# A change to a kernel

A Trainium2 kernel in Tile. Each change is traced through the code before it is run; then its result is given, and at the end why.

## The inputs

From the reference program:

~~~python
kernel_name = 'mk_adaln_d2_jaxref_r4_f5d11f'
~~~

The reference program's inputs, by name, type and shape:

~~~text
L0_attn_x: float32 [8, 512, 256]
L0_attn_norm_w: float32 [256]
L0_attn_Wq: float32 [256, 256]
L0_attn_Wk: float32 [256, 256]
L0_attn_Wv: float32 [256, 256]
L0_attn_Wqf: float32 [16, 16]
L0_attn_Wkf: float32 [16, 16]
L0_attn_Wout: float32 [512, 256]
L0_ffn_W_r: float32 [256, 256]
L0_ffn_W_k: float32 [256, 256]
L0_ffn_W_v: float32 [256, 256]
L0_ffn_mu_r: float32 [256]
L0_ffn_mu_k: float32 [256]
L0_c: float32 [8, 256]
L0_wmod: float32 [256, 1536]
L1_attn_w_qkv: float32 [256, 768]
L1_attn_w_proj: float32 [256, 256]
L1_attn_b_proj: float32 [256]
L1_ffn_w1_w: float32 [1024, 256]
L1_ffn_w1_s: float32 [1024]
L1_ffn_w2_w: float32 [1024, 256]
L1_ffn_w2_s: float32 [1024]
L1_ffn_h1_w: float32 [1024, 1024]
L1_ffn_h1_s: float32 [1024]
L1_ffn_h2_w: float32 [1024, 1024]
L1_ffn_h2_s: float32 [1024]
L1_ffn_w3_w: float32 [256, 1024]
L1_ffn_w3_s: float32 [256]
L1_c: float32 [8, 256]
L1_wmod: float32 [256, 1536]
~~~

## The kernel

This version passes the check below. Parts that the changes do not touch are left out, as marked.

~~~python
from contextlib import ExitStack
import concourse.bass as bass
import concourse.tile as tile
from concourse import mybir
from concourse.masks import make_identity
from concourse._compat import with_exitstack
FP = mybir.dt.float32
BF = mybir.dt.bfloat16
FR = mybir.dt.float32r
I32 = mybir.dt.int32
AF = mybir.ActivationFunctionType
ALU = mybir.AluOpType
AX = mybir.AxisListType
PSUM = bass.MemoryType.PSUM
P = 128
B, T, D = 8, 512, 256
H, HD = 16, 16
NTB = T // P
NC = D // P
NG = 4
DH = 1024
NF = DH // P
WIN = 64
BIG = 3.0e38
def bcast(ap, shape, axis):
    return ap.unsqueeze(axis).to_broadcast(list(shape))
@with_exitstack
def adaln_two_layers_kernel(ctx: ExitStack, tc: tile.TileContext, t, out):
    nc = tc.nc
    const = ctx.enter_context(tc.tile_pool(name="const", bufs=1))
    def load(pool, name, shape, src, eng=None):
        dst = pool.tile(list(shape), FP, name=name, tag=name)
        (eng or nc.sync).dma_start(out=dst, in_=src)
        return dst
    ini = ExitStack()
    ipool = ini.enter_context(tc.tile_pool(name="ini", bufs=1, side="right"))
# ... lines 37 to 42 left out
    ident = const.tile([P, P], FP, name="ident", tag="ident")
    make_identity(nc, ident)
    eps5 = const.tile([P, 1], FP, name="eps5", tag="eps5")
    nc.vector.memset(eps5, 1e-5)
    eps6 = const.tile([P, 1], FP, name="eps6", tag="eps6")
    nc.vector.memset(eps6, 1e-6)
    one = const.tile([P, 1], FP, name="one", tag="one")
    nc.vector.memset(one, 1.0)
    half = const.tile([P, 2], FP, name="half", tag="half")
# ... lines 52 to 55 left out
    mod = ipool.tile([B, 6, D], FP, name="mod", tag="mod")
    dram = ctx.enter_context(tc.tile_pool(name="dram", bufs=1, space=bass.MemoryType.DRAM))
    mod_dram = dram.tile([B, 6, D], FP, name="mod_dram", tag="mod_dram")
    modf = const.tile([P, 6, NC, B], FP, name="modf", tag="modf")
    with tc.tile_pool(name="ps_ini", bufs=4, space=PSUM) as psi:
        def clamp(dst, src):
            neg = ipool.tile([B, D], FP, name="neg", tag="neg", bufs=2)
            sgn = ipool.tile([B, D], FP, name="sgn", tag="sgn", bufs=2)
            val = ipool.tile([B, D], FP, name="val", tag="val", bufs=2)
            nc.vector.tensor_copy(val, src)
            nc.vector.tensor_scalar(neg, val, -1.0, 0.25, ALU.mult, ALU.max)
            nc.vector.tensor_tensor(neg, neg, val, ALU.max)
            nc.vector.tensor_scalar(sgn, val, 0.0, 2.0, ALU.is_ge, ALU.mult)
            nc.vector.scalar_tensor_tensor(dst, sgn, -1.0, neg, ALU.add, ALU.mult)
        sT = []
        for layer in range(2):
            s = ipool.tile([P, NC, B], FP, name=f"s{layer}", tag=f"s{layer}")
            nc.scalar.activation(s, c_sb[layer], AF.Silu)
            sT.append(s)
        def rows(layer, v):
            ps = psi.tile([P, 512], FP, name="psi", tag="psi")
            for k in range(NC):
                nc.tensor.matmul(
                    ps[:B, :D],
                    sT[layer][:, k, :],
                    wm_sb[layer][:, k, v * D : (v + 1) * D],
                    start=(k == 0),
                    stop=(k == NC - 1),
                )
            return ps[:B, :D]
# ... lines 86 to 89 left out
        psf = psi.tile([P, 512], FP, name="psf", tag="psf", bufs=1)
# ... lines 91 to 105 left out
    x_mid = dram.tile([B, T, D], FP, name="x_mid", tag="x_mid")
    def layernorm(pool, x, bufs=2):
        st = pool.tile([P, NTB, 6], FP, name="st", tag="st", bufs=2)
        mv = pool.tile([P, NTB, 2], FP, name="mv", tag="mv", bufs=2)
        sd = pool.tile([P, NTB], FP, name="sd", tag="sd", bufs=2)
        rstd = pool.tile([P, NTB], FP, name="rstd", tag="rstd", bufs=2)
        xn = pool.tile([P, NTB, D], FP, name="xn", tag="xn", bufs=bufs)
# ... lines 113 to 122 left out
    def transposed(psum, src, put):
        for c in range(NC):
            ps = psum.tile([P, T], FP, name="mm", tag="mm")
            for j in range(NTB):
                nc.tensor.transpose(ps[:, j * P : (j + 1) * P], src[:, j, c * P : (c + 1) * P], ident)
            put(c, ps)
    def project(psum, w, col, src):
        ps = psum.tile([P, T], FP, name="mm", tag="mm")
        n = w.shape[1]
        for k in range(n):
            nc.tensor.matmul(
                ps, w[:, k, col : col + P], src[:, k, :T], start=(k == 0), stop=(k == n - 1)
            )
        return ps
    def project_rows(psum, src, w, put, col=0):
        n = w.shape[1]
        for j in range(0, NTB, 2):
            ps = psum.tile([P, 2, D], FP, name="mm", tag="mm")
# ... lines 141 to 150 left out
    def mod_rows(pool, b, first, n, bufs=2):
        bc = pool.tile([P, n, D], FP, name="bc", tag="bc", bufs=bufs)
        nc.sync.dma_start(out=bc, in_=mod_dram[b, first : first + n, :].partition_broadcast(P))
        return bc
    with ExitStack() as lctx:
        wp = lctx.enter_context(tc.tile_pool(name="w0", bufs=1))
        tok = lctx.enter_context(tc.tile_pool(name="tok0", bufs=1))
        fm = lctx.enter_context(tc.tile_pool(name="fm0", bufs=1))
        atp = lctx.enter_context(tc.tile_pool(name="at0", bufs=2))
        sc = lctx.enter_context(tc.tile_pool(name="sc0", bufs=3, space=PSUM))
        mm = lctx.enter_context(tc.tile_pool(name="mm0", bufs=2, space=PSUM))
        only0 = ExitStack()
        rp = only0.enter_context(tc.tile_pool(name="only0", bufs=1, side="right"))
        def weight(name, n=NC, cols=D):
            return load(rp, name, [P, n, cols], t[name].rearrange("(k p) n -> p k n", p=P))
        wqkv0 = wp.tile([P, NC, 3 * D], FP, name="wqkv", tag="wqkv")
# ... lines 167 to 179 left out
        wqk = wp.tile([P, P], FP, name="wqk", tag="wqk")
        wT = [rp.tile([P, P], FP, name=f"wT{i}", tag=f"wT{i}") for i in range(2)]
        ps = mm.tile([P, T], FP, name="mm", tag="mm")
# ... lines 183 to 187 left out
        wmask = rp.tile([P, 2, P], FP, name="wmask", tag="wmask")
# ... lines 189 to 200 left out
        hot = wp.tile([P, 2], FP, name="hot", tag="hot")
        for e in range(2):
            nc.vector.tensor_reduce(hot[:, e : e + 1], ident[:, 16 * (1 - e) :: 32], AX.X, ALU.add)
        hot2 = wp.tile([P, 2], FP, name="hot2", tag="hot2")
        nc.vector.tensor_scalar(hot2, hot, 2.0, None, ALU.mult)
        maxima = wp.tile([P, 8, P + 16], FP, name="maxima", tag="maxima")
        nc.gpsimd.memset(maxima, 0.0)
        vones = [wp.tile([P, NTB, H, 32], FP, name=f"vo{i}", tag=f"vo{i}") for i in range(2)]
        vswap = [rp.tile([P, NTB, H // 2, 32], FP, name=f"vs{i}", tag=f"vs{i}") for i in range(2)]
# ... lines 210 to 213 left out
        def when(time, what):
            plan.append((min(time, END0) + STEP0 * max(time - END0, 0.0), len(plan), what))
        def when1(time, what):
            slow = min(max(time, 0.0), END1)
            plan.append((20 * B + 0.6 + slow + STEP1 * (time - slow), len(plan), what))
        xs0, hTs, ready, ats, aws, sums, rows = {}, {}, {}, {}, {}, {}, {}
        def root(held, var, add):
            held["r"] = tok.tile([P, NTB], FP, name="rr", tag="rr", bufs=4)
            nc.scalar.activation(held["r"], var, AF.Ln, bias=add)
            nc.scalar.activation(held["r"], held["r"], AF.Exp, scale=-0.5)
        def better(held, var, add):
            r, v = held["r"], tok.tile([P, NTB], FP, name="rt", tag="rt", bufs=2)
            nc.vector.scalar_tensor_tensor(v, var, add, r, ALU.add, ALU.mult)
            nc.vector.tensor_tensor(v, v, r, ALU.mult)
            nc.vector.tensor_scalar(v, v, -0.5, 1.5, ALU.mult, ALU.add)
            nc.vector.tensor_tensor(r, r, v, ALU.mult)
        def normed(when, x, first, at_root, last, name, by_act=True):
            held = {}
            def stats(j):
                if j == 0:
                    held["st"] = tok.tile([P, NTB, 6], FP, name="st", tag="st", bufs=2)
                    held["mv"] = tok.tile([P, NTB, 2], FP, name="mv", tag="mv", bufs=2)
                nc.vector.bn_stats(held["st"][:, j, :], x()[:, j, :])
                nc.vector.bn_aggr(held["mv"][:, j, :], held["st"][:, j, :])
            def spread():
                better(held, held["mv"][:, :, 1], 1e-5)
                off = held["off"] = tok.tile([P, NTB], FP, name="off", tag="off", bufs=2)
                nc.vector.scalar_tensor_tensor(off, held["mv"][:, :, 0], -1.0, held["r"], ALU.mult, ALU.mult)
            def norm(j):
                if j == 0:
                    held["x"] = tok.tile([P, NTB, D], FP, name=name, tag=name)
                dst, src = held["x"][:, j, :], x()[:, j, :]
                r, off = held["r"][:, j : j + 1], held["off"][:, j : j + 1]
                if by_act:
                    nc.scalar.activation(dst, src, AF.Identity, bias=off, scale=r)
                else:
                    nc.vector.tensor_scalar(dst, src, r, off, ALU.mult, ALU.add)
# ... lines 251 to 256 left out
        def prepare(b):
            t0 = 20 * b
            held = {}
            def fetch():
                xs0[b] = tok.tile([P, NTB, D], FP, name="x", tag="x", bufs=4)
                nc.sync.dma_start(out=xs0[b], in_=t["L0_attn_x"][b].rearrange("(j p) d -> p j d", p=P))
                held["bc"] = mod_rows(rp, b, 0, 3, 1)
# ... lines 264 to 273 left out
            def modulated(i):
                h, x = ln["x"], xs0[b]
                if i < 2:
                    nc.gpsimd.tensor_tensor(h, h, row(i), (ALU.mult, ALU.add)[i])
                elif i == 2:
                    nc.gpsimd.tensor_tensor(h, h, row(2), ALU.mult)
                else:
                    nc.gpsimd.tensor_tensor(x, x, h, ALU.add)
            for i, at in enumerate((-16.5, -15.8, -11.9, -11.2)):
                when(t0 + at, lambda i=i: modulated(i))
            rms = {}
            def squares(j):
                if j == 0:
                    rms["ss"] = tok.tile([P, NTB], FP, name="ss", tag="ss", bufs=2)
                junk = tok.tile([P, T], BF, name="junk", tag="junk", bufs=2)[:, :D]
                nc.vector.tensor_tensor_reduce(
                    junk, ln["x"][:, j, :], ln["x"][:, j, :], 1.0 / D, 0.0, ALU.mult, ALU.add, rms["ss"][:, j : j + 1]
                )
            def scaled():
                held["hr"] = tok.tile([P, NTB, D], FP, name="hr", tag="hr")
                nc.gpsimd.tensor_tensor(held["hr"], ln["x"], bcast(rms["r"], [P, NTB, D], 2), ALU.mult)
            for j in range(NTB):
                when(t0 - 14.4 + 0.15 * j, lambda j=j: squares(j))
# ... lines 297 to 299 left out
            def by_features(c):
                ps = held["hT", c] = mm.tile([P, T], FP, name="mm", tag="mm")
                for j in range(NTB):
                    nc.tensor.transpose(ps[:, j * P : (j + 1) * P], held["hr"][:, j, c * P : (c + 1) * P], ident)
            def kept_features(c):
                if c == 0:
                    hTs[b] = fm.tile([P, NC, T], FP, name="hT", tag="hT")
                nc.scalar.copy(hTs[b][:, c, :], held.pop(("hT", c)))
# ... lines 308 to 310 left out
            def projected(c, which):
                if which == "m":
                    ps = mm.tile([P, T], FP, name="mm", tag="mm")
                    nc.tensor.matmul(ps, wqk, held["q", c], start=True, stop=True)
                else:
                    ps = project(mm, wq if which == "q" else wk, c * P, hTs[b])
                held[which, c, "ps"] = ps
            def whole(c):
                held["q", c] = tok.tile([P, T], FP, name="qf", tag="flat", bufs=2)
                nc.vector.tensor_copy(held["q", c], held["q", c, "ps"])
            def apart(c, which, e):
                if e == 0:
                    ready[b, c, which] = fm.tile(
# ... lines 324 to 342 left out
            def values_of(j):
                ps = held["v", j] = mm.tile([P, 2, D], FP, name="mm", tag="mm")
                for i in range(2):
                    for k in range(NC):
                        nc.tensor.matmul(
                            ps[:, i, :],
                            hTs[b][:, k, (j + i) * P : (j + i + 1) * P],
                            wv[:, k, :],
                            start=(k == 0),
                            stop=(k == NC - 1),
                        )
            def kept_values(j, e):
                vo, vs = vones[b % 2], vswap[b % 2]
                if e is None:
                    nc.scalar.copy(
                        vo[:, j : j + 2, :, 0:HD], held["v", j].rearrange("p j (h d) -> p j h d", d=HD)
                    )
                else:
                    here, there = slice(64 * e, 64 * e + 64), slice(64 - 64 * e, 128 - 64 * e)
                    src = vo[there, j : j + 2].rearrange("p j (q e) d -> p j q e d", e=2)
                    nc.vector.tensor_copy(vs[here, j : j + 2, :, 0:HD], src[:, :, :, e, 0:HD])
# ... lines 364 to 367 left out
        def lin_scores(m, e, bank, p, ps):
# ... lines 369 to 381 left out
            def post():
                at = ats[m, e, bank, p] = atp.tile(
                    [P, 2, T - P * min(bank, 1)], FP, name="at", tag=f"at{bank}", bufs=4 - bank
                )
                nc.scalar.activation(at, ps[:, :, :o], AF.Square, scale=0.5)
                for o0 in ((0,), (0,), (0, 256))[bank]:
                    d = at[:, :, o0 : o0 + P]
                    nc.gpsimd.affine_select(
                        out=d, in_=d, pattern=[[0, 2], [1, P]], compare_op=ALU.is_ge, fill=0.0,
                        base=0, channel_multiplier=-1,
                    )
            return mats, [post]
        def win_scores(m, h, p, ps):
            q, k = ready[m // 2, m % 2, "q"], ready[m // 2, m % 2, "k"]
            mats, posts = [], []
            for ii in range(4):
# ... lines 398 to 409 left out
                for i in range(2):
                    def post(i=i, ii=ii, blk=4 * h + ii):
                        junk = tok.tile([P, T], BF, name="junk", tag="junk", bufs=2)[:, :P]
                        col = 64 * p + 32 * i + 16
                        nc.vector.tensor_tensor_reduce(
                            junk, ps[:, i, ii * P : (ii + 1) * P], wmask[:, int(blk > 0), :], -1.0, BIG,
                            ALU.add, ALU.min, maxima[:, blk, col : col + 1],
                        )
                    posts.append(post)
            return mats, posts
        def shifted(m, e):
            b, c = m // 2, m % 2
            ps = sums["A", e] = mm.tile([P, T], FP, name="mm", tag="mm")
            here = slice(64 * e, 64 * e + 64)
            for i in range(8):
                nc.tensor.transpose(
                    ps[:, 64 * i : 64 * i + 64], maxima[here, i, 16 * e : 16 * e + P], ident[here, here]
                )
        def kept_shifted(m, e):
            qs = ready[m, "qs", e] = fm.tile([P, T], FP, name="qs", tag="qs", bufs=2)
            nc.vector.tensor_tensor(qs, sums["A", e], ready[m // 2, m % 2, "q"][:, e, :], ALU.add)
        def win_weights(m, h, p, ps):
# ... lines 432 to 446 left out
            def post():
                at = aws[m, h, p] = rp.tile([P, 2, T], FP, name="aw", tag="aw", bufs=4)
                n = T if h == 0 else T - 64
                nc.scalar.activation(at[:, :, :n], ps[:, :, :n], AF.Exp, scale=0.25)
                for e in range(2):
# ... lines 452 to 457 left out
                    for d, sign in cuts:
                        nc.gpsimd.affine_select(
                            out=d, in_=d, pattern=[[0, d.shape[1]], [sign, 64]], compare_op=ALU.is_ge, fill=0.0,
                            base=0, channel_multiplier=-sign,
# ... lines 462 to 464 left out
        def step(s):
            m, i = divmod(s, 10)
            todo = []
            if i in (0, 2, 4, 5, 7, 9):
                if m < 2 * B:
                    e, bank = divmod((0, 2, 4, 5, 7, 9).index(i), 3)
                    for p in range(2):
                        todo.append(lin_scores(m, e, bank, p, sc.tile([P, 2, T], FP, name="sc", tag="sc")))
            else:
                h, p = divmod((1, 3, 6, 8).index(i), 2)
                if m > 0:
                    todo.append(win_weights(m - 1, h, 1 - p, sc.tile([P, 2, T], FP, name="sc", tag="sc")))
                if m < 2 * B:
                    todo.append(win_scores(m, h, p, sc.tile([P, 2, T], FP, name="sc", tag="sc")))
# ... lines 479 to 486 left out
        def finish_step(s, i):
            for f in held_posts[s][i]:
                f()
        def lin_values(m, e):
            b, c = divmod(m, 2)
            sums[m, e] = mm.tile([P, T], FP, name="mm", tag="mm")
# ... lines 493 to 502 left out
        def win_values(m):
            b, c = divmod(m, 2)
            for e in range(2):
                sums[m, 2 + e] = mm.tile([P, T], FP, name="mm", tag="mm")
# ... lines 507 to 524 left out
        def kept_sums(m, i):
            ys = tok.tile([P, T], FP, name="ys", tag="ys", bufs=3)
            nc.scalar.copy(ys, sums[m, i])
            sums[m, i] = ys
        def by_tokens(m, i):
            ps = mm.tile([P, NTB, NG, 32], FP, name="mm", tag="mm")
            for j in range(NTB):
                nc.tensor.transpose(ps[:, j].rearrange("p g d -> p (g d)"), sums[m, i][:, j * P : (j + 1) * P], ident)
            sums[m, i] = ps
        def normalized(m, i):
            b, c = divmod(m, 2)
            e, n = i % 2, 2 * (i // 2) + c
            if e == 0:
                rows[b, n] = tok.tile([P, NTB, P], FP, name="rows", tag="rows", bufs=2)
            ps = sums.pop((m, i))
            rz = tok.tile([P, NTB, NG], FP, name="rz", tag="rz", bufs=2)
# ... lines 541 to 551 left out
        def finish(b):
            t0 = 20 * b
            held = {}
            def scaled_weights(i):
                bc = rp.tile([P, 1, D], FP, name="br", tag="br")
                nc.sync.dma_start(out=bc, in_=mod_dram[b, 2 + i : 3 + i, :].partition_broadcast(P))
                w, n = ((wout, 4), (wfv, 2))[i]
                held["w", i] = rp.tile([P, n, D], FP, name=f"ws{i}", tag=("xr", "ws1")[i])
                nc.gpsimd.tensor_tensor(held["w", i], w, bcast(bc[:, 0, :], [P, n, D], 1), ALU.mult)
            when(t0 + 26.0, lambda: scaled_weights(0))
            when(t0 + 41.2, lambda: scaled_weights(1))
            def features(c):
                ps = held["c", c] = mm.tile([P, T], FP, name="mm", tag="mm")
                for j in range(NTB):
                    nc.tensor.transpose(ps[:, j * P : (j + 1) * P], rows[b, c][:, j, :], ident)
            def kept_features(c):
                held["cat", c] = (rp if c else fm).tile([P, T], FP, name=f"cat{c}", tag=f"cat{c}", bufs=1 if c else 2)
                nc.scalar.copy(held["cat", c], held.pop(("c", c)))
            for c, at in enumerate((13.95, 23.95, 24.4, 34.4)):
                when(t0 + at, lambda c=c: features(c))
                when(t0 + at + 0.15, lambda c=c: kept_features(c))
            def token_product(key, w, n, src, j, i):
                if i == 0:
                    held[key] = mm.tile([P, 2, D], FP, name="mm", tag="mm")
                for k in range(n):
                    nc.tensor.matmul(
                        held[key][:, i, :],
                        src(k)[:, (j + i) * P : (j + i + 1) * P],
                        w[:, k, :],
                        start=(k == 0),
                        stop=(k == n - 1),
                    )
            def added(j):
                x = xs0[b]
                nc.vector.tensor_tensor(x[:, j : j + 2, :], x[:, j : j + 2, :], held.pop("o"), ALU.add)
# ... lines 587 to 590 left out
            ln = normed(
# ... lines 592 to 594 left out
                t0 + 36.5,
                [t0 + 37.4 + 0.15 * j for j in range(NTB)],
# ... lines 597 to 599 left out
            def by_features(c):
                ps = held["hT", c] = mm.tile([P, T], FP, name="mm", tag="mm")
                for j in range(NTB):
                    nc.tensor.transpose(ps[:, j * P : (j + 1) * P], ln["x"][:, j, c * P : (c + 1) * P], ident)
            def modulated(c):
                if c == 0:
                    held["h"] = rp.tile([P, NC, T + 1], FP, name="hf", tag="hf")
                    nc.vector.memset(held["h"][:, :, 0:1], 0.0)
                nc.scalar.activation(
                    held["h"][:, c, 1:],
                    held.pop(("hT", c)),
                    AF.Identity,
                    bias=modf[:, 0, c, b : b + 1],
                    scale=modf[:, 1, c, b : b + 1],
                )
# ... lines 615 to 617 left out
            def mixed(i, c):
                h = held["h"]
                if i == 0:
                    held["df"] = rp.tile([P, NC, T], FP, name="df", tag="df")
                    nc.gpsimd.tensor_tensor(held["df"], h[:, :, 1:], h[:, :, :T], ALU.subtract)
                    return
                name, mu = (None, ("xk", muk), ("xr", mur))[i]
                if c == 0:
                    held[name] = rp.tile([P, NC, T], FP, name=name, tag=name)
                nc.vector.scalar_tensor_tensor(
                    held[name][:, c, :], held["df"][:, c, :], mu[:, c : c + 1], h[:, c, :T], ALU.mult, ALU.add
                )
# ... lines 630 to 632 left out
            def keys(c):
                held["k", c] = project(mm, wfk, c * P, held["xk"])
            def squared(c):
                if c == 0:
                    held["ka"] = rp.tile([P, NC, T], FP, name="ka", tag="df")
                ps = held.pop(("k", c))
                if b < B - 1:
                    relu = tok.tile([P, T], FP, name="relu", tag="rot")
                else:
                    relu = rp.tile([P, 2, T], FP, name="relu", tag="aw", bufs=4)[:, 0, :]
                nc.scalar.activation(relu, ps, AF.Relu)
                nc.vector.tensor_tensor(held["ka"][:, c, :], ps, relu, ALU.mult)
# ... lines 645 to 647 left out
            def gate(j):
                if j == 0:
                    held["rg"] = rp.tile([P, NTB, D], FP, name="rg", tag="xk")
                nc.scalar.activation(held["rg"][:, j : j + 2, :], held.pop("r"), AF.Exp, scale=-1.0)
            def gate_of(i):
                if i == 0:
                    nc.scalar.activation(held["rg"], held["rg"], AF.Ln, bias=one)
                else:
                    nc.scalar.activation(held["rg"], held["rg"], AF.Exp, scale=-1.0)
# ... lines 657 to 662 left out
            def out_of(j, i):
                x = xs0[b]
                if i == 0:
                    r = held["rg"][:, j : j + 2, :]
                    nc.vector.tensor_tensor(r, r, held.pop("o"), ALU.mult)
                else:
                    nc.gpsimd.tensor_tensor(
                        x[:, j : j + 2, :], x[:, j : j + 2, :], held["rg"][:, j : j + 2, :], ALU.add
                    )
                    if j == 2:
                        nc.sync.dma_start(out=x_mid[b].rearrange("(j p) d -> p j d", p=P), in_=x)
# ... lines 674 to 700 left out
        def bring(i):
            if i == 0:
                got1["wqkv"] = wp.tile([P, NC, 3 * D], FP, name="wqkv", tag="wqkv")
                nc.sync.dma_start(out=got1["wqkv"], in_=t["L1_attn_w_qkv"].rearrange("(k p) n -> p k n", p=P))
            elif i == 1:
                got1["rope"] = fm.tile([P, 2, T], FP, name="rope", tag="qm", bufs=2)
                nc.sync.dma_start(out=got1["rope"][:, 0, :], in_=t["rope_cos"])
                nc.sync.dma_start(out=got1["rope"][:, 1, :], in_=t["rope_sin"])
            elif i == 2:
                cmask = got1["cmask"] = fm.tile([P, T], FP, name="cmask", tag="cat0", bufs=2)
                nc.gpsimd.memset(cmask, 0.0)
                diag = cmask[:, T - P : T]
                nc.gpsimd.affine_select(
                    out=diag, in_=diag, pattern=[[-1, P]], compare_op=ALU.is_ge, fill=-4e9, base=0, channel_multiplier=1
                )
            elif i == 3:
                home = [rp.tile([P, 2, T], FP, name="home", tag="aw", bufs=4) for _ in range(2)]
                got1["wproj"], wps[0] = (home[0][:, i, :].rearrange("p (k n) -> p k n", k=NC) for i in range(2))
                got1["bproj"], got1["bc"] = (home[1][:, 0, i * D : (i + 1) * D] for i in range(2))
                nc.sync.dma_start(out=got1["wproj"], in_=w_proj)
                nc.sync.dma_start(out=got1["bproj"], in_=t["L1_attn_b_proj"].partition_broadcast(P))
                nc.sync.dma_start(out=got1["bc"], in_=mod_dram[0, 4, :].partition_broadcast(P))
            else:
                only0.close()
                fpool = ctx.enter_context(tc.tile_pool(name="ffn_w", bufs=1, side="right"))
                lp = got1["lp"] = only1.enter_context(tc.tile_pool(name="only1", bufs=1, side="right"))
                got1["wproj"] = load(lp, "wproj", [P, NC, D], w_proj)
                got1["bproj"] = load(lp, "bproj", [P, D], t["L1_attn_b_proj"].partition_broadcast(P))
                for name, n, cols in (("w1T", NC, DH), ("w2T", NC, DH), ("w3T", NF, D)):
                    dst = full[name] = fpool.tile([P, n, cols], FR, name=name, tag=name)
                    nc.gpsimd.dma_start(out=dst, in_=t[name].rearrange("(k p) n -> p k n", p=P))
                for name in ("w1_s_cols", "w2_s_cols", "h1_s_cols", "h2_s_cols"):
                    full[name] = load(fpool, name, [P, NF], t[name])
                full["w3_s"] = load(fpool, "w3_s", [P, D], t["L1_ffn_w3_s"].partition_broadcast(P))
                full["x0"] = fpool.tile([P, NTB, D], FP, name="x0", tag="x0")
                full["low"] = fpool.tile([P, 22], FP, name="low", tag="low")
                full["flag"] = fpool.tile([1, 1], I32, name="flag", tag="flag")
        w_proj = t["L1_attn_w_proj"].rearrange("(k p) n -> p k n", p=P)
        only1, full = ExitStack(), {}
        for i, at in enumerate((146.2, 150.0, 157.0, 171.5)):
            when(at, lambda i=i: bring(i))
        when1(48.2, lambda: bring(4))
        raws = [
            t[name].rearrange("(m k p) n -> m p k n", p=P, k=1024 // cols)[m]
            for name, cols, ms in (("w1T", DH, 2), ("w2T", DH, 2), ("w3T", D, 2), ("h1T", DH, 8), ("h2T", DH, 8))
            for m in range(ms)
        ]
        def look(m):
            raw = looks[m] = got1["lp"].tile([P, 1024], FP, name="raw", tag="raw")
            nc.sync.dma_start(out=raw.rearrange("p (k n) -> p k n", k=raws[m].shape[1]), in_=raws[m])
        def low_bits(m, i):
            bits = looks[m].bitcast(I32)
            if i == 0:
                nc.vector.tensor_single_scalar(bits, bits, 0xFFF, ALU.bitwise_and)
            else:
                nc.vector.tensor_reduce(full["low"][:, m : m + 1], bits, AX.X, ALU.max)
        looks = {}
        def looked():
            worst = got1["lp"].tile([P, 1], FP, name="worst", tag="worst")
            nc.vector.tensor_reduce(worst, full["low"], AX.X, ALU.max)
            ps = mm.tile([P, T], FP, name="mm", tag="mm")
            nc.tensor.matmul(ps[0:1, 0:1], one, worst, start=True, stop=True)
            nc.vector.tensor_scalar(full["flag"], ps[0:1, 0:1], 1.0, None, ALU.min)
        swap = [i + 8 if i % 16 < 8 else i - 8 for i in range(32)]
        xs1, hT1, ready1, qss, ats1, yss, rows1, wps = {}, {}, {}, {}, {}, {}, {}, {}
        def prepare1(b):
            t0 = 24 * b
            def fetch():
                xs1[b] = tok.tile([P, NTB, D], FP, name="x", tag="x", bufs=4)
                nc.gpsimd.dma_start(out=xs1[b], in_=x_mid[b].rearrange("(j p) d -> p j d", p=P))
            early = ((135.5, (138.7, 0.3), 139.75, (142.15, 0.4)), (153.0, (160.6, 1.0), 164.6, (165.2, 0.3)))
            usual = (t0 - 37.0, (t0 - 33.6, 1.0), t0 - 29.4, (t0 - 28.6, 0.6))
            if b == 3:
                usual = (t0 - 35.6, (t0 - 32.4, 0.6), *usual[2:])
            begin, (first, more), at_root, (last, apart_) = (early + (usual,))[min(b, 2)]
            in_time = when if b < 2 else when1
            in_time(begin, fetch)
            ln = normed(
# ... lines 779 to 786 left out
            def fold(i):
                if i == 0:
                    held["bc"] = mod_rows(got1["lp"], b, 4, 1, 1)[:, 0, :] if b else got1["bc"]
                    if b:
                        wps[b] = got1["lp"].tile([P, NC, D], FP, name="wps", tag="wps", bufs=2)
                elif i == 1:
                    bc = held["bc"]
                    nc.gpsimd.tensor_tensor(wps[b], got1["wproj"], bcast(bc, [P, NC, D], 1), ALU.mult)
                    nc.gpsimd.tensor_tensor(bc, bc, got1["bproj"], ALU.mult)
                else:
                    h = xs1[b][:, 2 * i - 4 : 2 * i - 2, :]
                    nc.gpsimd.tensor_tensor(h, h, bcast(held["bc"], [P, 2, D], 1), ALU.add)
            at = (31.0, 49.0)[b] if b < 2 else t0 + 6.5
            for i in range(4):
                when1(at + (0.0, 3.0, 4.0, 5.0)[i], lambda i=i: fold(i))
            def by_features(c):
                ps = mm.tile([P, T], FP, name="mm", tag="mm")
                for j in range(NTB):
                    nc.tensor.transpose(ps[:, j * P : (j + 1) * P], ln["x"][:, j, c * P : (c + 1) * P], ident)
                held["hT", c] = ps
            def modulated(c):
                if c == 0:
                    home = (fm, "qm", 2) if b == 1 else ((fm, "hT", 1), (tok, "hr", 1))[b % 2]
                    hT1[b] = home[0].tile([P, NC, T], FP, name="hT", tag=home[1], bufs=home[2])
                nc.scalar.activation(
                    hT1[b][:, c, :],
                    held.pop(("hT", c)),
                    AF.Identity,
                    bias=modf[:, 2, c, b : b + 1],
                    scale=modf[:, 3, c, b : b + 1],
                )
            for c, at in enumerate(((148.38, 149.4), (166.45, 168.9), (t0 - 24.55, t0 - 18.55))[min(b, 2)]):
                in_time(at, lambda c=c: by_features(c))
                in_time(at + (0.12 if b == 0 else 0.45), lambda c=c: modulated(c))
            def rotation(c, which, in_time, at, then, turn, last):
                got = {}
                def projected(k):
                    if k == 0:
                        got["ps"] = mm.tile([P, T], FP, name="mm", tag="mm")
                    col = (D if which == "k" else 0) + c * P
                    nc.tensor.matmul(
                        got["ps"], got1["wqkv"][:, k, col : col + P], hT1[b][:, k, :], start=(k == 0), stop=(k == NC - 1)
                    )
                def copied():
                    got["flat"] = tok.tile([P, T], FP, name="flat", tag="flat", bufs=2)
                    nc.scalar.copy(got["flat"], got["ps"])
                def swapped():
                    got["rot"] = tok.tile([P, T], FP, name="rot", tag="rot")
                    nc.vector.stream_shuffle(got["rot"], got["flat"], swap)
                def rotated(i):
                    flat, rot = got["flat"], got["rot"]
                    dst, m1, op = ((rot, got1["rope"][:, 1, :], ALU.mult), (flat, got1["rope"][:, 0, :], ALU.mult), (flat, rot, ALU.add))[i]
                    nc.gpsimd.tensor_tensor(dst, dst, m1, op)
                def apart(e):
                    if e == 0:
                        ready1[b, c, which] = fm.tile(
                            [P, 2, T], FP, name=which, tag="q" + which, bufs=3 if which == "k" else 2
                        )
                    nc.scalar.activation(
                        ready1[b, c, which][:, e, :],
                        got["flat"],
                        AF.Identity,
                        bias=hot[:, e : e + 1] if which == "k" else 0.0,
                        scale=half[:, e : e + 1],
                    )
                for k in range(NC):
                    in_time(at[k], lambda k=k: projected(k))
                in_time(then, copied)
                in_time(turn[0], swapped)
                for i in range(3):
                    in_time(turn[1 + i], lambda i=i: rotated(i))
                for e in range(2):
                    in_time(last[e], lambda e=e: apart(e))
            for c, which, at, begin, then, turn, last in (
                (0, "k", -11.55, 152.50, 153.0, (153.3, 153.6, 154.2, 154.8), (156.0, 156.3)),
                (0, "q", -8.55, 153.50, 154.1, (155.0, 155.4, 156.0, 156.6), (157.9, 158.2)),
                (1, "k", 0.45, 156.70, 157.2, (157.5, 158.0, 158.6, 159.2), (160.3, 160.8)),
                (1, "q", 3.45, 157.70, 158.3, (159.9, 160.2, 160.8, 161.4), (162.2, 162.7)),
            ):
                if b == 0:
                    rotation(c, which, when, (begin, begin), then, turn, last)
                else:
                    at += t0
                    turn = [at + i for i in (2.1, 2.4, 3.3, 4.2)]
                    near = b == 1 and at < 30.0
                    rotation(c, which, when1, (at, at + (0.05 if near else 1)), at + (0.5 if near else 1.6), turn, (at + 5.3, at + 6.1))
            def values_of(j, i):
                if i == 0:
                    held["v"] = mm.tile([P, 2, D], FP, name="mm", tag="mm")
                for k in range(NC):
                    nc.tensor.matmul(
                        held["v"][:, i, :],
                        hT1[b][:, k, (j + i) * P : (j + i + 1) * P],
                        got1["wqkv"][:, k, 2 * D : 3 * D],
                        start=(k == 0),
                        stop=(k == NC - 1),
                    )
            def kept_values(j):
                ps = held.pop("v")
                nc.scalar.copy(vones[b % 2][:, j : j + 2, :, 0:HD], ps.rearrange("p j (h d) -> p j h d", d=HD))
            for j, at in ((0, t0 + 6.45), (2, t0 + 9.45)):
                if b == 0:
                    at = (6.7, 8.7)[j // 2]
                for i in range(2):
                    when1(at + (i if b > 1 else 0.05), lambda j=j, i=i: values_of(j, i))
                when1(at + (1.6 if b > 1 else 0.45), lambda j=j: kept_values(j))
        def scores(n, step):
            b, c, e = units[n]
            bank, gs = step // 2, ((0, 1), (2, 3))[step % 2]
            q, k = ready1[b, c, "q"], ready1[b, c, "k"]
            ps = sc.tile([P, 2, T], FP, name="sc", tag="sc")
            o, mats, posts = 0, [], []
            for qb in ((3,), (2,), (1, 0))[bank]:
                m = (qb + 1) * P
                for i, g in enumerate(gs):
                    r = slice(32 * g, 32 * g + 32)
                    def mat(i=i, r=r, qb=qb, m=m, o=o):
                        nc.tensor.matmul(
                            ps[:, i, o : o + m],
                            q[r, e, qb * P : (qb + 1) * P],
                            k[r, e, :m],
                            start=True,
                            stop=True,
                        )
                    def post(i=i, g=g, qb=qb, m=m, o=o):
                        col = 32 * g + 16
                        junk = tok.tile([P, T], BF, name="junk", tag="junk", bufs=2)
# ... lines 914 to 928 left out
        def shifted1(n):
            b, c, e = units[n]
            ps = mm.tile([P, T], FP, name="mm", tag="mm")
            for qb in range(NTB):
                nc.tensor.transpose(
                    ps[:, qb * P : (qb + 1) * P], maxima[:, NTB * e + qb, 16 * e : 16 * e + P], ident
                )
            held_sh[n] = ps
        def kept_shifted1(n):
            b, c, e = units[n]
            qss[n] = fm.tile([P, T], FP, name="qs", tag="qs", bufs=2)
            nc.vector.tensor_tensor(qss[n], held_sh.pop(n), ready1[b, c, "q"][:, e, :], ALU.add)
        def weights(n, step):
# ... lines 942 to 945 left out
            ps = sc.tile([P, 2, T], FP, name="sc", tag="sc")
            o, mats = 0, []
            for kb in kbs:
                m = T - kb * P
                for i, g in enumerate(gs):
                    r = slice(32 * g, 32 * g + 32)
                    def mat(i=i, r=r, kb=kb, m=m, o=o):
                        nc.tensor.matmul(
                            ps[:, i, o : o + m], k[r, e, kb * P : (kb + 1) * P], qs[r, kb * P : T], start=True, stop=True
                        )
                    mats.append(mat)
                o += m
            def post(o=o):
                at = ats1[n, bank, gs[0] // 2] = atp.tile(
# ... lines 960 to 962 left out
                for o0 in ((0,), (0,), (0, 256))[bank]:
                    d = at[:, :, o0 : o0 + P]
                    nc.gpsimd.affine_select(
                        out=d,
                        in_=d,
# ... lines 968 to 974 left out
        def values(n):
            b, c, e = units[n]
            yss[n] = mm.tile([P, T], FP, name="mm", tag="mm")
# ... lines 978 to 987 left out
        def kept_sums1(n):
            ys = tok.tile([P, T], FP, name="ys", tag="ys", bufs=3)
            nc.scalar.copy(ys, yss[n])
            yss[n] = ys
        def by_tokens1(n):
            ps = mm.tile([P, NTB, NG, 32], FP, name="mm", tag="mm")
            for j in range(NTB):
                nc.tensor.transpose(ps[:, j].rearrange("p g d -> p (g d)"), yss[n][:, j * P : (j + 1) * P], ident)
            yss[n] = ps
        def normalized1(n):
            b, c, e = units[n]
            if e == 0:
                rows1[b, c] = tok.tile([P, NTB, P], FP, name="rows", tag="rows", bufs=2)
            ps = yss.pop(n)
            rz = tok.tile([P, NTB, NG], FP, name="rz", tag="rz", bufs=2)
# ... lines 1003 to 1009 left out
        def project_out(b):
            t0 = 24 * b
            held = {}
            def features(c):
                if c == 0:
                    if b == 0:
                        got1["aT"] = fm.tile([P, NC, T], FP, name="aT", tag="qm", bufs=2)
                ps = held["a"] = mm.tile([P, T], FP, name="mm", tag="mm")
                for j in range(NTB):
                    nc.tensor.transpose(ps[:, j * P : (j + 1) * P], rows1[b, c][:, j, :], ident)
            def kept_features(c):
                nc.scalar.copy(got1["aT"][:, c, :], held.pop("a"))
            for c in range(NC):
                when1(t0 + 35.45 + 6 * c, lambda c=c: features(c))
                when1(t0 + 35.9 + 6 * c, lambda c=c: kept_features(c))
            def out_of(j, i):
                if i == 0:
                    held["o"] = mm.tile([P, 2, D], FP, name="mm", tag="mm")
                for k in range(NC):
                    nc.tensor.matmul(
                        held["o"][:, i, :],
                        got1["aT"][:, k, (j + i) * P : (j + i + 1) * P],
                        wps[b][:, k, :],
                        start=(k == 0),
                        stop=(k == NC - 1),
                    )
            def added(j):
                x = xs1[b]
                nc.vector.tensor_tensor(x[:, j : j + 2, :], x[:, j : j + 2, :], held.pop("o"), ALU.add)
                if j == 2:
                    nc.sync.dma_start(out=x_mid[b].rearrange("(j p) d -> p j d", p=P), in_=x)
            for j, at in ((0, 42.45), (2, 45.45)):
                for i in range(2):
                    when1(t0 + at + i, lambda j=j, i=i: out_of(j, i))
                when1(t0 + at + 1.6, lambda j=j: added(j))
        units = [(b, c, e) for b in range(B) for c in range(NC) for e in range(2)]
        LAG = 8
        def step1(s):
            todo = []
            if 0 <= s - LAG < 6 * len(units):
                todo.append(weights((s - LAG) // 6, s % 6))
            if s < 6 * len(units):
                todo.append(scores(s // 6, s % 6))
            for i in range(0, 4, 2):
                for mats, _ in todo:
                    for m in mats[i : i + 2]:
                        m()
            held_posts1[s] = [p for _, posts in todo for p in posts]
        held_posts1 = {}
        def finish_step1(s):
            for p in held_posts1.pop(s):
                p()
        for s in range(6 * len(units) + LAG):
            when1(s, lambda s=s: step1(s))
            when1(s + 0.3, lambda s=s: finish_step1(s))
        for n in range(len(units)):
            when1(6 * n + (6.5 if n else 7.5), lambda n=n: shifted1(n))
            when1(6 * n + (6.7 if n else 7.7), lambda n=n: kept_shifted1(n))
            when1(6 * n + 14.45, lambda n=n: values(n))
            when1(6 * n + 15.2, lambda n=n: kept_sums1(n))
            when1(6 * n + 17.5, lambda n=n: by_tokens1(n))
            when1(6 * n + 17.8, lambda n=n: normalized1(n))
        for b in range(B):
            prepare1(b)
            project_out(b)
            for m in range(3 * b, min(3 * b + 3, len(raws))):
                at = 50 + 6 * m
                when1(at, lambda m=m: look(m))
                for i in range(2):
                    when1(at + 5.6 + i, lambda m=m, i=i: low_bits(m, i))
        when1(24 * 3, lambda: nc.gpsimd.dma_start(out=full["x0"], in_=x_mid[0].rearrange("(j p) d -> p j d", p=P)))
        when1(24 * B + 2, looked)
        tc.keep_in_program_order(nc.scalar.preload_act_table_set("natural_log_exp_and_others"))
        with tc.manual_schedule():
# ... lines 1084 to 1086 left out
    def feed_forward(exact):
        with ExitStack() as fctx:
            hp = fctx.enter_context(tc.tile_pool(name=f"hw{exact}", bufs=1 if exact else 3))
            gp = fctx.enter_context(tc.tile_pool(name=f"g2{exact}", bufs=2))
            tok = fctx.enter_context(tc.tile_pool(name=f"tok2{exact}", bufs=1))
            mm = fctx.enter_context(tc.tile_pool(name=f"mm2{exact}", bufs=8, space=PSUM))
            if exact:
                h1 = hp.tile([P, NF, DH], FR, name="h1", tag="h1")
                h2 = hp.tile([P, NF, DH], FR, name="h2", tag="h2")
                for dst, name in ((h1, "h1T"), (h2, "h2T")):
                    src = t[name].rearrange("(k p) n -> p k n", p=P)
                    for k in range(NF):
                        nc.gpsimd.dma_start(out=dst[:, k, :], in_=src[:, k, :])
                full.update(h1T=h1, h2T=h2)
            def split(hi, lo, src):
                nc.vector.tensor_copy(hi, src)
                nc.vector.tensor_tensor(lo, src, hi.bitcast(FP), ALU.subtract)
            def halves(name, pool, n):
                if not exact:
                    whole = pool.tile([P, n, T], FP, name=name, tag=name[0])
                    return [whole], lambda k: whole[:, k, :], lambda k: None
                parts = [pool.tile([P, n, T], FR, name=name + e, tag=name[0] + e) for e in "hl"]
                held = {}
                def row(k):
                    held[k] = tok.tile([P, T], FP, name="row", tag="row", bufs=3)
                    return held[k]
                return parts, row, lambda k: split(parts[0][:, k, :], parts[1][:, k, :], held.pop(k))
            def times(name, n, col, parts):
                ps = mm.tile([P, T], FP, name="mm", tag="mm")
                if exact:
                    w, col = full[name], col
                else:
                    w = hp.tile([P, n, P], FP, name="ws", tag="ws" + str(n))
# ... lines 1120 to 1123 left out
                for k in range(n):
                    for i, part in enumerate(parts):
                        nc.tensor.matmul(
                            ps,
# ... lines 1128 to 1133 left out
            if exact:
                w3s = full["w3T"]
            else:
                w3s = load(hp, "w3g", [P, NF, D], t["w3T"].rearrange("(k p) n -> p k n", p=P))
            xs = {0: full["x0"]}
            xns = [layernorm(tok, xs[0], 1)]
            for b in range(B):
                x = xs.pop(b)
                if b + 1 < B:
                    xs[b + 1] = tok.tile([P, NTB, D], FP, name="x", tag="x", bufs=2)
                    nc.sync.dma_start(out=xs[b + 1], in_=x_mid[b + 1].rearrange("(j p) d -> p j d", p=P))
                bc = mod_rows(tok, b, 5, 1, 1)
                gb = bc[:, 0, :]
                nc.vector.tensor_tensor(gb, gb, full["w3_s"], ALU.mult)
                hn = xns.pop(0)
                h, row, done = halves("hT", tok, NC)
                def put_h(c, ps):
                    nc.vector.tensor_scalar(
                        row(c),
                        ps,
                        modf[:, 5, c, b : b + 1],
                        modf[:, 4, c, b : b + 1],
                        ALU.mult,
                        ALU.add,
                    )
                    done(c)
                transposed(mm, hn, put_h)
                g1, row, done = halves("g1", gp, NF)
                for f in range(NF):
                    pa = times("w1T", NC, f * P, h)
                    pb = times("w2T", NC, f * P, h)
                    sg = tok.tile([P, T], FP, name="sg", tag="sg")
                    nc.scalar.activation(sg, pa, AF.Silu, scale=full["w1_s_cols"][:, f : f + 1])
                    nc.vector.scalar_tensor_tensor(row(f), pb, full["w2_s_cols"][:, f : f + 1], sg, ALU.mult, ALU.mult)
                    done(f)
                g2, row, done = halves("g2", gp, NF)
                for f in range(NF):
                    ps = times("h1T", NF, f * P, g1)
                    nc.scalar.activation(row(f), ps, AF.Gelu, scale=full["h1_s_cols"][:, f : f + 1])
                    done(f)
                if b + 1 < B:
                    xns.append(layernorm(tok, xs[b + 1], 1))
                g3, row, done = halves("g3", gp, NF)
                for f in range(NF):
                    ps = times("h2T", NF, f * P, g2)
                    nc.scalar.activation(row(f), ps, AF.Gelu, scale=full["h2_s_cols"][:, f : f + 1])
                    done(f)
                for j in range(0, NTB, 2):
                    ps = mm.tile([P, 2, D], FP, name="mm", tag="mm")
# ... lines 1183 to 1192 left out
                    tmp = tok.tile([P, 2, D], FP, name="tmp", tag="row", bufs=3)
# ... lines 1194 to 1204 left out
def _layout(inputs):
    import numpy as np
    a = {k: np.asarray(v) for k, v in inputs.items()}
    cols = lambda v: v.reshape(-1, P).T
    def blocks(w):
        m = np.zeros((P, P), w.dtype)
        for i in range(0, P, HD):
            m[i : i + HD, i : i + HD] = w
        return m
# ... lines 1214 to 1216 left out
    cos = np.tile(np.concatenate([cos, cos]), (P // HD, 1)).astype(np.float32)
    sin = np.tile(np.concatenate([-sin, sin]), (P // HD, 1)).astype(np.float32)
# ... lines 1219 to 1247 left out
def kernel(**inputs):
# ... lines 1249 to 1253 left out
    for name, v in _layout(inputs).items():
        arrays[f"in_{name}_dram"] = v
        aps[name] = nc.dram_tensor(f"in_{name}_dram", v.shape, mybir.dt.from_np(v.dtype), kind="ExternalInput").ap()
    out = nc.dram_tensor("out_0_dram", (B, T, D), FP, kind="ExternalOutput").ap()
# ... lines 1258 to 1262 left out
~~~

## The check

Each version is built for the chip and then run in the instruction-level simulator with its race detector on. The run must end, and the outputs must be finite and agree with the reference within bounds. A version can fail by a data race, a semaphore race, a deadlock, NaN or inf, wrong values, a read of memory that it has not written, or a refusal by the build. The simulator fills memory that was never written with NaN and refuses most reads of bytes that still belong to an earlier tile. Tile gives a tile its slot at its first write; tiles of one tag take their slots in the order in which the code first writes them, while other ready work may be reordered; a deadlock over slots is found when the kernel is built.

## Change 1, to the kernel above

~~~diff
--- before.py
+++ after.py
@@ -592,8 +592,8 @@
                 when,
                 lambda: xs0[b],
                 [t0 + i for i in (35.6, 35.8, 36.28, 36.29)],
-                t0 + 36.5,
-                [t0 + 37.4 + 0.15 * j for j in range(NTB)],
+                t0 + (36.5 if b < B - 1 else 37.0),
+                [t0 + (37.4 if b < B - 1 else 37.6) + 0.15 * j for j in range(NTB)],
                 "hr",
                 b == B - 1,
             )
@@ -726,9 +726,8 @@
                 lp = got1["lp"] = only1.enter_context(tc.tile_pool(name="only1", bufs=1, side="right"))
                 got1["wproj"] = load(lp, "wproj", [P, NC, D], w_proj)
                 got1["bproj"] = load(lp, "bproj", [P, D], t["L1_attn_b_proj"].partition_broadcast(P))
-                for name, n, cols in (("w1T", NC, DH), ("w2T", NC, DH), ("w3T", NF, D)):
-                    dst = full[name] = fpool.tile([P, n, cols], FR, name=name, tag=name)
-                    nc.gpsimd.dma_start(out=dst, in_=t[name].rearrange("(k p) n -> p k n", p=P))
+                for i, (name, n, cols) in enumerate((("w1T", NC, DH), ("w2T", NC, DH), ("w3T", NF, D))):
+                    full[name] = fpool.tile([P, n, cols], FR, name=name, tag=name)
                 for name in ("w1_s_cols", "w2_s_cols", "h1_s_cols", "h2_s_cols"):
                     full[name] = load(fpool, name, [P, NF], t[name])
                 full["w3_s"] = load(fpool, "w3_s", [P, D], t["L1_ffn_w3_s"].partition_broadcast(P))
@@ -740,6 +739,11 @@
         for i, at in enumerate((146.2, 150.0, 157.0, 171.5)):
             when(at, lambda i=i: bring(i))
         when1(48.2, lambda: bring(4))
+        for i, name in enumerate(("w1T", "w2T", "w3T")):
+            when1(
+                62.9 + 6 * i,
+                lambda name=name: nc.gpsimd.dma_start(out=full[name], in_=t[name].rearrange("(k p) n -> p k n", p=P)),
+            )
         raws = [
             t[name].rearrange("(m k p) n -> m p k n", p=P, k=1024 // cols)[m]
             for name, cols, ms in (("w1T", DH, 2), ("w2T", DH, 2), ("w3T", D, 2), ("h1T", DH, 8), ("h2T", DH, 8))
@@ -796,9 +800,9 @@
                 else:
                     h = xs1[b][:, 2 * i - 4 : 2 * i - 2, :]
                     nc.gpsimd.tensor_tensor(h, h, bcast(held["bc"], [P, 2, D], 1), ALU.add)
-            at = (31.0, 49.0)[b] if b < 2 else t0 + 6.5
+            at = (31.0, 49.0, 61.0)[b] if b < 3 else t0 + 6.5
             for i in range(4):
-                when1(at + (0.0, 3.0, 4.0, 5.0)[i], lambda i=i: fold(i))
+                when1(at + (0.0, 9.0, 10.0, 11.0)[i] if b == 1 else at + (0.0, 3.0, 4.0, 5.0)[i], lambda i=i: fold(i))
             def by_features(c):
                 ps = mm.tile([P, T], FP, name="mm", tag="mm")
                 for j in range(NTB):
@@ -860,8 +864,8 @@
             for c, which, at, begin, then, turn, last in (
                 (0, "k", -11.55, 152.50, 153.0, (153.3, 153.6, 154.2, 154.8), (156.0, 156.3)),
                 (0, "q", -8.55, 153.50, 154.1, (155.0, 155.4, 156.0, 156.6), (157.9, 158.2)),
-                (1, "k", 0.45, 156.70, 157.2, (157.5, 158.0, 158.6, 159.2), (160.3, 160.8)),
-                (1, "q", 3.45, 157.70, 158.3, (159.9, 160.2, 160.8, 161.4), (162.2, 162.7)),
+                (1, "k", 0.45, 156.70, 157.2, (157.5, 158.0, 158.6, 159.2), (161.3, 162.3)),
+                (1, "q", 3.45, 157.70, 158.3, (159.9, 160.2, 160.8, 161.4), (163.3, 164.3)),
             ):
                 if b == 0:
                     rotation(c, which, when, (begin, begin), then, turn, last)
~~~

### Trace

1. The hunks in order.
 - Hunk 1, `finish`'s `normed`: for b = 7 only, the root moves from t0+36.5 to t0+37.0. The four norms start at t0+37.6 instead of t0+37.4. Tags are `rr`, `rt`, `off`, `hr`.
 - Hunk 2, `bring(4)`: the three FR tiles w1T, w2T, w3T are still made in `fpool`, but their loads are removed.
 - Hunk 3: those loads return as `when1` entries at 62.9, 68.9 and 74.9.
 - Hunk 4, `fold`: b=1 runs at 49, 58, 59, 60 (was 49, 52, 53, 54). b=2 runs at 61, 64, 65, 66 (was 54.5, 57.5, 58.5, 59.5). Tags are `bc` (1 buffer) and `wps` (2) in `only1`.
 - Hunk 5, `rotation` b=0, c=1: the two `apart` calls for k move to 161.3/162.3 and for q to 163.3/164.3. Tags are `flat`, `qk`, `qq`.

2. Hunk 1, producers. With t0=140, stats run at 175.6, 175.8, 176.28, 176.29, so the last is before the root at 177.0. `root` creates `held["r"]`. `spread` creates `held["off"]`, and `norm` reads both. Does `spread` still precede norm(0)? Its offset from at_root is in left-out lines 251 to 256. The gap is now 177.6−177.0 = 0.6. The printed `early` entry for b=1 has at_root 164.6 and last 165.2, also 0.6, on the same `when` clock. If the left-out call passes those numbers straight through, the same ordering already holds there.

3. Hunk 1, consumers. The norms now run at 177.6, 177.75, 177.9, 178.05; the last was 177.85. `by_features(c)` transposes `ln["x"][:, j, ...]` for all four j, so it must be planned after 178.05. Its time is in left-out lines 615 to 617. The window at risk is only (177.85, 178.05], and no printed line places it. This stays open as a small risk. The later writes of xs0[7] by `out_of` come after projections that depend on these transposes.

4. Hunk 1, shared tags. Layer 1's b=2 shares `tok`: root at when1(18.6), key 179.2, and norms at when1(19.4), key 180.0, if END0 and END1 do not bend them. Under that condition the b=7 root at 177.0 and norms to 178.05 remain earlier. Each `tile()` call sits inside its closure, so request order follows plan order. `rr` has 4 buffers; `off` has 2. The b=7 `off` is last read at 178.05. No cycle arises there.

5. Hunk 2. `full[name] = fpool.tile([P, n, cols], FR, ...)` still runs at when1(48.2), before `full[name]` is looked up at 62.9. Does a later first write disturb `lp`, opened above `fpool` on the right side? `full["x0"]` is likewise made at 48.2 and first written at when1(72), and `full["low"]` is written later still, each with its own tag. The three weights join that pattern with no new bytes, so the space does not change.

6. Hunk 3. Trips: i=0 gives w1T at 62.9, i=1 w2T at 68.9, i=2 w3T at 74.9. The lambda binds `name=name`, so the later loops over `name` do not change it. The source view is the same `(k p) n -> p k n`, and the shapes [128,2,1024], [128,2,1024], [128,8,256] match. FP to FR is a cast, which the Trainium skill's DMA page allows only from GpSimd; the issuer is still `nc.gpsimd`. Readers: `look` reads `raws`, built from `t[name]`, not `full`. `times` and `w3s = full["w3T"]` are in `feed_forward`, after the plan. All three loads are planned before `when1(24 * B + 2, looked)` = 194, so each tile is written before its first read, and the tracked dependency supplies the completion wait.

7. Neighbours of the new loads on GpSimd. Just after 62.9 comes fold b=2 at 64; x0's load is at 72, after x_mid[0]'s store at 47.05; w3T comes at 74.9. The destinations are private tags. Their memory once belonged to `rp`, closed at 48.2, so the loads wait on releases of accesses planned earlier. A wait pointing only backward in the plan forms no cycle.

8. Hunk 4, `bc`, one buffer. The b=1 tile is loaded at 49, after `lp` exists at 48.2, and last read by fold(3) at 60. The b=2 load is at 61, after 60, and its last read is at 66. b=3 begins at 72+6.5=78.5. Had b=2 stayed at 54.5, `bc` would have been requested with reads still to come; `(31.0, 49.0, 61.0)[b] if b < 3` removes that.

9. Hunk 4, `wps`, two buffers. wps[1] is written at 58 and read by `out_of` at 66.45 to 70.45. wps[2] is written at 64 and read from 90.45. wps[3] is written at 81.5, after wps[1]'s last read at 70.45. wps[0] lives in `rp`'s `aw`; its last use is at 46.45, before the close at 48.2. `got1["wproj"]` and `got1["bproj"]` at 58 are the copies loaded at 48.2.

10. Hunk 4, the residual. fold(2) and fold(3) add the bias to xs1[1] at 59 and 60. `added(0)` for b=1 runs at 24+42.45+1.6 = 68.05, and fetch of b=1 at 153.0 with norms from 165.2 came earlier. For b=2, norms begin around 19.4, folds are at 65 and 66, and `added` is at 92.05. Each half is still normalized before and projected after the bias.

11. Hunk 5, `flat`, two buffers. The copies are at 153.0, 154.1, 157.2, 158.3. The third reuses the first, last read at 156.3; the fourth reuses the second, last read at 158.2. The third and fourth are now held until 162.3 and 164.3. The next request is b=1's copy at when1(12.95), key 171.98. Rotations to 161.4 finish writing flat: k's at 159.2 < 161.3, q's at 161.4 < 163.3.

12. Hunk 5, readers. The first reader of ready1[0,1,·] is unit 2, `step1(12)`, key 171.41. Could hidden END0/STEP0 push 164.3 past it? hT1[1]'s second half, `when(169.35)`, must precede its `projected(1)` at when1(12.5), key 171.71. If STEP0 ≤ 1, 164.3 maps no higher than 164.3. If above 1 and END0 is below 164.3, it maps more than 5 below 171.71; otherwise it is unchanged. All are under 171.41. The next `qk` request is at when1(17.75), so first-write order is unchanged.

13. Weighing. Hunks 2 to 5 close on printed order. The riskiest access is the transpose of `hr` in `finish(7)` against the norm at 178.05, whose consumer time is unprinted; the 0.6 gap at `early` covers the producer side only. No printed line shows a fault, so the forecast is that the version passes.

Verdict before the run: it passes the check (chance of passing: 88 in 100).

### Result

The version passed the check. It also gave the right result on a Trainium2 chip.

## Why change 1 passed

A near version deadlocked:

~~~text
DeadlockException: Deadlock detected!
Tile bc_11542 (needed by I-11543, InstDMACopy from kernel.py::153) is waiting for a slot of tag 'bc' (without tag= or offset=, a tile's tag is its name) of pool 'only1' (bufs=1); all of that tag's slots are held by bc_11387.
If the tiles on a line above must be live at the same time, raise bufs= for their tag or give some of them another tag.
  line 1262, in kernel: with _tile.TileContext(nc) as tc:
~~~

From that version to this one:

~~~diff
--- before.py
+++ after.py
@@ -801,5 +801,5 @@
                     h = xs1[b][:, 2 * i - 4 : 2 * i - 2, :]
                     nc.gpsimd.tensor_tensor(h, h, bcast(held["bc"], [P, 2, D], 1), ALU.add)
-            at = (31.0, 49.0)[b] if b < 2 else t0 + 6.5
+            at = (31.0, 49.0, 61.0)[b] if b < 3 else t0 + 6.5
             for i in range(4):
                 when1(at + (0.0, 9.0, 10.0, 11.0)[i] if b == 1 else at + (0.0, 3.0, 4.0, 5.0)[i], lambda i=i: fold(i))
~~~

The tightest place is tag `bc` in pool `only1`, with one buffer, filled by `mod_rows(got1["lp"], b, 4, 1, 1)`. The change stretches b=1's fold to 49, 58, 59 and 60, and `fold(1)`, `fold(2)` and `fold(3)` all still read `held["bc"]`.

In the near version b=2 kept `t0 + 6.5` = 54.5. Its `dma_start` into a new `bc` was therefore planned before b=1's reads at 58, 59 and 60. The slot could be released only by accesses that stand later in the plan, and b=2's `fold(1)` at 57.5, which reads the new `bc`, stands ahead of them on GpSimd, whose order is fixed under `tc.manual_schedule()`. The message agrees: `bc_11542`, needed by the DMA copy I-11543, waits on the only slot, held by `bc_11387`. These are likely the b=2 and b=1 tiles, since the message names no batch and the only differing line moves b=2.

`at = (31.0, 49.0, 61.0)[b] if b < 3 else t0 + 6.5` puts that request at 61, after 60. The b=2 tile is last read at 66, and b=3 asks at 78.5.

The deciding rule, from the message and the code's plan times, is that a one-slot tag may not be requested again while a read of its earlier tile is planned behind a read of the new tile on the same engine. The moved weight loads keep their GpSimd issuer and precede every printed reader.

The trace in hindsight. The forecast was right, and step 8 decided it: it found 54.5 against reads up to 60, which is the near version's deadlock. Step 7 is false at "Just after 62.9 comes fold b=2 at 64": b=3's c=0 k rotation has at = 60.45, so its GpSimd `rotated(1)` comes at 63.75. That does not touch the verdict. Step 5 is false where it says that `full["low"]` is written later still than when1(72): `low_bits(0, 1)` first writes it at 50 + 5.6 + 1 = 56.6. The tile is still made at 48.2 and first written later, so the pattern that the step describes holds. The times of steps 8 to 10 recount correctly. Step 3 left open the consumer of `hr` in left-out lines; the pass settles that no fault shows there. Step 2 rested on an assumed pass-through of times to `normed`, step 4 on unprinted END0 and END1, and step 7's account of reused `rp` memory on an unprinted layout.

To carry over. When a change delays reads of a tile from a one-buffer tag under a manual schedule, compute the planned time of the next request of that tag and check that it falls after the last delayed read.
